# A change to a kernel

A Trainium2 kernel in raw Bass. Each change is traced through the code before it is run; then its result is given, and at the end why.

## The inputs

From the reference program:

~~~python
kernel_name = 'mk_hybrid_d1_jaxref_r8_8713a9'
~~~

The reference program's inputs, by name, type and shape:

~~~text
L0_attn_a_x: float32 [8, 256, 128]
L0_attn_a_Wq: float32 [128, 128]
L0_attn_a_bq: float32 [128]
L0_attn_a_Wk: float32 [128, 128]
L0_attn_a_bk: float32 [128]
L0_attn_a_Wv: float32 [128, 128]
L0_attn_a_bv: float32 [128]
L0_attn_a_Wo: float32 [128, 128]
L0_attn_a_bo: float32 [128]
L0_attn_b_W_K: float32 [16, 64, 128]
L0_attn_b_W_Q: float32 [16, 64, 128]
L0_attn_b_W_V: float32 [16, 64, 128]
L0_attn_b_W_O: float32 [128, 1024]
L0_ffn_centroids: float32 [8, 128]
L0_ffn_ln_g: float32 [8, 128]
L0_ffn_ln_b: float32 [8, 128]
L0_ffn_w1: float32 [8, 512, 128]
L0_ffn_b1: float32 [8, 512]
L0_ffn_w2: float32 [8, 128, 512]
L0_ffn_b2: float32 [8, 128]
~~~

## The kernel

This version passes the check below. Parts that the changes do not touch are left out, as marked.

~~~python
from contextlib import ExitStack
import concourse.bass as bass
from concourse import mybir
F32 = mybir.dt.float32
BF16 = mybir.dt.bfloat16
I32 = mybir.dt.int32
ALU = mybir.AluOpType
ACT = mybir.ActivationFunctionType
AX = mybir.AxisListType
P = 128
NB = 8
L = 256
T = L // P
NT = NB * T
D = 128
EPS = 1e-5
HA = 16
DHA = D // HA
OFFS = ((64, 32, 16, 8, 4, 2, 1, 0), (128, 64, 32, 16, 8, 4, 2, 1, 0))
ISCALE_A = float(DHA) ** -0.5
NU = NT // 4
UL = 4 * P
W_A = P + L
SLOTS = 10
CHUNK = 2 * NB * P
PRODS = 3
PAIRED = (((0, 0), (2, 0), (4, 0), (6, 0)), ((1, 0), (3, 0), (5, 0), (7, 0), (0, 1)))
ROUNDS = NB // 2
NR = T * ROUNDS
RP = 3
HB = 16
DHB = 64
NPAIR = HB // 2
STEPS = NPAIR // 2
RELOAD = ((0, 1), (1, 4), (4, 6), (6, 8))
RING = 4
BLOCKS = 3
MASKED = -1e30
NE = 8
F = 512
FC = F // P
NTOK = NB * L
NSLOT = (NTOK + NE * (P - 1)) // P
NDYN = NSLOT - NE
JMAX = NTOK // P - 1
GT = 4
NG = NT // GT
ROW = 2 * D + 2
WP = F + FC + 2
XR, WR, YR = 8, 4, 4
XS_AT = WR * WP + XR * ROW + 2 * F
SKIP = 4096.0
C_ID, C_BEFORE, C_CAUSAL, C_FIRST, C_UPTO = 0, 128, 256, 384, 392
C_SLOT = C_UPTO + NE * NE
C_NEXT = C_SLOT + NDYN
C_FULL = C_NEXT + NDYN
C_TOKEN = C_FULL + JMAX
C_PART = C_TOKEN + NT
C_REGION = C_PART + 1
C_COLS = C_REGION + GT * NE
def constants():
# ... lines 62 to 76 left out
    c[:, C_REGION:C_REGION + GT * NE] = np.tile(NTOK * e, GT)
    return c
def selections():
    import numpy as np
    r = np.arange(P)
    to = np.zeros((P, 2, 2 * HA), np.float32)
    for i in range(2):
        to[:, i, i * HA:(i + 1) * HA] = r[:, None] // DHA == np.arange(HA)[None]
    back = np.zeros((P, ROUNDS, P), np.float32)
    for k in range(ROUNDS):
        back[:, k] = (r[:, None] % 64 // HA == k) & (r[:, None] % HA == r[None] // DHA)
    return np.concatenate([to.reshape(P, -1), back.reshape(P, -1)], axis=1)
def view(tile, offset, dims, rows=P):
    step = tile[:].ap[0][0]
    return bass.AP(tile, offset, [[step, rows]] + [list(d) for d in dims])
class Own:
    def __init__(self, eng, sem, per):
        self.eng, self.sem, self.per, self.n = eng, sem, per, 0
    def turn(self, b):
        assert self.n in (0, self.per)
        self.base, self.n = b * self.per, 0
    def after(self, ins):
        self.n += 1
        assert self.n <= self.per
        ins.then_inc(self.sem, 1)
        self.eng.wait_ge(self.sem, self.base + self.n)
def need(eng, sem, n):
    if not isinstance(n, int) or n > 0:
        eng.wait_ge(sem, n)
def hybrid_layer(nc, x_in, w_a, wo_a, b_a, bo_a, w_b, wo_b, cent, w1, w2, b2, sel_in, const, out):
    ctx = ExitStack()
    with ctx:
        def sb(name, shape, dt=F32):
            return ctx.enter_context(nc.sbuf_tensor(name, shape, dt))
        def sem(name):
            return ctx.enter_context(nc.semaphore(name))
        def sems(prefix, names):
            return [sem(prefix + n) for n in names.split()]
        ps = ctx.enter_context(nc.psum_tensor("ps", [P, 8 * 512], F32))
        wide = ps
        bank = [ps[:, (5 + i) * 512:(6 + i) * 512] for i in range(3)]
        cst = sb("cst", [P, C_COLS])
# ... lines 119 to 147 left out
        before = sb("before", [P, P], BF16)
# ... lines 149 to 160 left out
        pack = sb("pack", [P, NT * ROW])
# ... lines 162 to 194 left out
        xs_dram = nc.dram_tensor("sorted_in", (NE * NTOK, ROW), F32, kind="Internal").ap()
        x_dram = nc.dram_tensor("after_ffn", (NTOK, D), F32, kind="Internal").ap()
# ... lines 197 to 222 left out
        def loaded(tile, engine, limit):
            return nc.values_load_multi_w_load_instructions(
                tile[0:1, :], engines=[engine], min_val=0, max_val=limit,
                skip_runtime_bounds_check_because="clamped on the chip to this range")[1]
        def landed(k, s, ring, total=NSLOT):
            return 16 * (k * ((total - 1 - s % ring) // ring + 1) + s // ring)
        def wait_all(eng, sem_list, k, total):
            for i, sm in enumerate(sem_list):
                eng.wait_ge(sm, landed(k + 1, i, len(sem_list), total))
        def w1_of(s):
            return (wps, s * WP) if s < NE else (wring[(s - NE) % WR], 0)
# ... lines 234 to 240 left out
        def at(b, j):
            return (b + j // STEPS, j % STEPS)
        def nth(n):
            return n[0] * STEPS + n[1]
        def ok(n):
            return not isinstance(n[0], int) or 0 <= n[0] < NB
        def all_steps(step, lead, tail):
            for i in range(-lead, NB * STEPS + tail):
                step(*at(0, i))
        def group_at(n):
            return divmod(nth(n) - 2 * STEPS - 1, 2 * STEPS)
        def place_of(k, p):
            return p if k == 0 else p % GT // 2 * NB + p // GT * 2 + p % 2
        def p_at(n, x, hh, t):
            return ((n[1] % 2 * 2 + x) * 2 + hh) * BLOCKS * P + t * P
        def m_at(n, x):
            return (n[1] % 2 * 2 + x) * 2 * T
        def some(b):
            return not isinstance(b, int) or 0 <= b < NB
        def least(b, n):
            return b if not isinstance(b, int) else min(b, n)
        def batch_at(place):
            return place % ROUNDS * 2 + place // ROUNDS
        def score_at(t, s):
            return s * P if t == 0 else 4 * 512 - (len(OFFS[1]) - s) * P
        def rest(t):
            return len(OFFS[t])
        def window(t, b, off):
            return b * W_A + P + t * P - off
        def e_bank(i):
            return (4, 6, 2)[i % 3] * 512
        def o_bank(r):
            return r // 2 % 2 * 512
        @block.sync
        def _(sp):
            xv = x_in.rearrange("b (t p) d -> t p b d", p=P)
            xr = xres[:].rearrange("p (n d) -> p n d", d=D)
            def load_x(i):
                sp.dma_start(xr[:, 4 * i:4 * i + 4, :], xv[i // 2][:, i % 2 * 4:i % 2 * 4 + 4, :]).then_inc(in_x[i], 16)
            load_x(0)
            sp.dma_start(cst[:], const).then_inc(in_c, 16)
            load_x(1)
            sp.dma_start(wa[:], w_a).then_inc(in_a, 16)
# ... lines 284 to 295 left out
            sp.dma_start(xs_dram.rearrange("(p n r) d -> p n (r d)", p=P, r=8),
                         view(zero, 0, [[0, NE * NTOK // P // 8], [1, 8 * ROW]])).then_inc(filled, 16)
            def slots(k):
                def load(s):
                    need(sp, f_ys, k * NSLOT + max(s - XR + 1, 0))
                    src = xs_dram[s * NTOK:s * NTOK + P, :] if s < NE else xs_dram[bass.ds(at_r[s - NE], P), :]
                    sp.dma_start(xs[s % XR][:], src).then_inc(f_ld[s % XR], 16)
                def load_w(d):
                    need(sp, f_y, k * NSLOT + (NE + d - WR + 1 if d >= WR else 0))
                    sp.dma_start(wring[d % WR][:], w1[:, bass.ds(at_w[d], WP)]).then_inc(f_wl[d % WR], 16)
                sp.wait_ge(f_sent, (k + 1) * NT * 16)
# ... lines 307 to 328 left out
        def _(pool):
# ... lines 330 to 334 left out
            pool.wait_ge(zeroed, 1)
            for u in range(NU):
                pool.wait_ge(a_ve, u + 1)
                nc.gpsimd.tensor_tensor(rstd[:, 4 * u:4 * u + 4], veps[:, 4 * u:4 * u + 4], mhalf[:, 0:4],
                                        ALU.pow).then_inc(a_rs, 1)
            own = Own(pool, own_sum, 1)
            def add_up(r):
                own.turn(r)
                pool.wait_ge(a_pv, 3 * r + 2)
                need(pool, a_sum, r)
                o = r % RP * 2 * SLOTS * P
                own.after(nc.gpsimd.tensor_tensor(view(sum4, 0, [[4 * P, 2], [1, 4 * P]]),
                                                  view(pv, o, [[SLOTS * P, 2], [1, 4 * P]]),
                                                  view(pv, o + 4 * P, [[SLOTS * P, 2], [1, 4 * P]]), ALU.add))
                need(pool, a_y, r - RP + 1)
                nc.gpsimd.tensor_tensor(view(sum2, r % RP * 4 * P, [[2 * P, 2], [1, 2 * P]]),
                                        view(sum4, 0, [[4 * P, 2], [1, 2 * P]]),
                                        view(sum4, 2 * P, [[4 * P, 2], [1, 2 * P]]), ALU.add).then_inc(a_sum, 1)
            for r in range(NR):
                add_up(r)
            def powers(k, g):
                pool.wait_ge(f_ve, k * NG + g + 1)
                c = 2 * g * GT
                nc.gpsimd.tensor_tensor(rr[:, c:c + 2 * GT], vv[:, c:c + 2 * GT], mhalf[:, 0:2 * GT],
                                        ALU.pow).then_inc(f_rs, 1)
            def dispatch(k, g, tiles=range(GT)):
                n = k * NG + g + 1
                pool.wait_ge(f_row, n)
                pool.wait_ge(f_vh, n)
                pool.wait_ge(f_res, n)
                pool.wait_ge(f_al, n)
                for i in tiles:
                    t = g * GT + i
                    nc.gpsimd.indirect_dma_start(
                        out=xs_dram, out_offset=bass.IndirectOffsetOnAxis(ap=row[:, t:t + 1], axis=0),
                        in_=pack[:, t * ROW:(t + 1) * ROW], in_offset=None).then_inc(f_sent, 16)
            def give_back(k, s, place):
                q = s % YR
                pool.wait_ge(f_ys, k * NSLOT + s + 1)
                nc.gpsimd.indirect_dma_start(
                    out=place, out_offset=bass.IndirectOffsetOnAxis(ap=dest[q][:, 0:1], axis=0),
                    in_=ys[q][:], in_offset=None, bounds_check=NTOK - 1, oob_is_err=False).then_inc(f_st[q], 16)
            pool.wait_ge(filled, 16)
            for g in range(NG):
                powers(0, g)
            for g in range(NG):
                dispatch(0, g)
            for s in range(NSLOT):
                give_back(0, s, x_dram)
            def powers_b(q):
                lo, n = RELOAD[q][0], RELOAD[q][1] - RELOAD[q][0]
                pool.wait_ge(n_ve, q + 1)
                nc.gpsimd.tensor_tensor(view(rstd, lo, [[NB, T], [1, n]]), view(veps, lo, [[NB, T], [1, n]]),
                                        view(mhalf, 0, [[n, T], [1, n]]), ALU.pow).then_inc(n_rs, 1)
            def divide(b, j):
                n = (b, j)
                for x in range(2):
                    pool.wait_ge(b_r, 2 * nth(n) + x + 1)
                    for t in range(T):
                        px = view(pb, p_at(n, x, 0, t), [[BLOCKS * P, 2], [1, (t + 1) * P]])
                        last = nc.gpsimd.tensor_tensor(
                            px, px, view(prec, m_at(n, x) + t * 2, [[1, 2], [0, (t + 1) * P]]), ALU.mult)
                    last.then_inc(b_n, 1)
            def step(b, j):
                n = (b, j)
                divide(b, j)
                if n in ((0, 1), (0, 2)):
                    powers_b(j + 1)
                h, d = group_at(n)
                if 0 <= h < NG - 1 and d == 2:
                    powers(1, h)
                if 0 <= h < NG - 1 and d == 7:
                    dispatch(1, h, [0])
                if 1 <= h and d < GT - 1:
                    dispatch(1, h - 1, [d + 1])
            for i in range(XR):
                pool.wait_ge(f_ld[i], landed(1, i, XR))
            powers_b(0)
            powers_b(1)
            all_steps(step, 0, 0)
            dispatch(1, NG - 2)
            powers(1, NG - 1)
            dispatch(1, NG - 1)
            for s in range(NSLOT):
                give_back(1, s, out.rearrange("b l d -> (b l) d"))
        @block.scalar
        def _(act):
            def turned(u):
                act.wait_ge(a_xT, u + 1)
                need(act, a_proj, 3 * (u - 1))
                nc.scalar.copy(xnT[:, u % 2 * UL:(u % 2 + 1) * UL], bank[0]).then_inc(a_xTs, 1)
            def projected(u, i):
                t, b = u // 2, u % 2 * 4
                rows = [[W_A, 4], [1, P]]
                dst = (view(qT, u * UL, [[P, 4], [1, P]]), view(kT, window(t, b, 0), rows),
                       view(vT, window(t, b, 0), rows))[i]
                act.wait_ge(a_proj, 3 * u + i + 1)
                nc.scalar.activation(dst, view(wide, (6, 7, 4)[i] * 512, [[P, 4], [1, P]]), ACT.Identity,
                                     bias=ba[:, i:i + 1]).then_inc(a_qkv, 1)
            def sum_values():
                act.wait_ge(a_qkv, 3 * NU)
                for b in range(NB):
                    v = vT[:, window(0, b, 0):window(0, b, 0) + L]
                    last = nc.scalar.activation(v, v, ACT.Identity, accum_out=vsum[:, b:b + 1])
                last.then_inc(a_vs, 1)
            def exps_a(t):
                act.wait_ge(a_lm, t + 1)
                e, n = t * SLOTS * P, rest(t) * P
                nc.scalar.activation(ex[:, e + n:e + n + P], smax[:, t * P:(t + 1) * P], ACT.Exp, scale=-ISCALE_A)
                nc.scalar.activation(ex[:, e:e + n], ex[:, e:e + n], ACT.Exp, scale=ISCALE_A).then_inc(a_e, 1)
# ... lines 445 to 447 left out
            nc.scalar.copy(region[:], cst[0:1, C_REGION:C_REGION + GT * NE])
            nc.scalar.copy(causal[:], cst[:, C_CAUSAL:C_CAUSAL + P]).then_inc(in_r, 1)
            turned(0)
            act.wait_ge(in_a, 5 * 16)
            act.wait_ge(zeroed, 1)
            for u in range(NU):
                projected(u, 0)
                projected(u, 1)
                if u + 1 < NU:
                    turned(u + 1)
                projected(u, 2)
            sum_values()
            for t in range(T):
                exps_a(t)
            def residual(k, g):
                n = k * NG + g + 1
                act.wait_ge(f_cf, n)
                for t in range(g * GT, (g + 1) * GT):
                    x = place_of(k, t) * D
                    last = nc.scalar.activation(pack[:, t * ROW + D:t * ROW + 2 * D], xres[:, x:x + D],
                                                ACT.Identity, bias=shift[:, t:t + 1], scale=plus[:, t:t + 1])
                last.then_inc(f_res, 1)
            def turned_v(k, g):
                n = k * NG + g
                act.wait_ge(f_vT, n + 1)
                need(act, f_aff, n)
                nc.scalar.copy(vTt[:], bank[k][:]).then_inc(f_vTs, 1)
            def exps(k, g):
                act.wait_ge(f_am, k * NG + g + 1)
                nc.scalar.activation(ea[:, g * GT:(g + 1) * GT], arg[:, g * GT:(g + 1) * GT],
                                     ACT.Exp).then_inc(f_ea, 1)
            def ffn(k):
                def normed(s):
                    m = k * NSLOT + s
                    tile, c = w1_of(s)
                    act.wait_ge(f_tx, m + 1)
                    need(act, f_h, m - 1)
                    if s >= NE:
                        act.wait_ge(f_wl[(s - NE) % WR], landed(k, s - NE, WR, NDYN) + 16)
                    nc.scalar.activation(xsT[s % 2][:], turned_ps[s % 2][:, 0:P], ACT.Identity,
                                         bias=tile[:, c + F + FC + 1:c + F + FC + 2],
                                         scale=tile[:, c + F + FC:c + F + FC + 1]).then_inc(f_xs, 1)
                def hidden(s):
                    m = k * NSLOT + s
                    tile, b = w1_of(s)
                    act.wait_ge(f_h, m + 1)
                    need(act, f_y, m - 1)
                    for c in (0, 1):
                        last = nc.scalar.activation(hT[s % 2][:, c * P:(c + 1) * P],
                                                    hid_act[s % 2][:, c * P:(c + 1) * P], ACT.Relu,
                                                    bias=tile[:, b + F + c:b + F + c + 1])
                    last.then_inc(f_ha, 1)
                normed(0)
                normed(1)
                for s in range(NSLOT):
                    hidden(s)
                    if s + 2 < NSLOT:
                        normed(s + 2)
            for g in range(NG + 1):
                if g < NG:
                    residual(0, g)
                    turned_v(0, g)
                if g > 0:
                    exps(0, g - 1)
            act.wait_ge(in_f, 4 * 16)
            ffn(0)
            def exp_b(n, x):
                act.wait_ge(b_mx, 2 * nth(n) + x + 1)
                for hh in range(2):
                    for t in range(T):
                        o, m = p_at(n, x, hh, t), m_at(n, x) + t * 2 + hh
                        c = (2 * x + hh) * 512 + t * P
                        last = nc.scalar.activation(pb[:, o:o + (t + 1) * P], wide[:, c:c + (t + 1) * P], ACT.Exp,
                                                    bias=nmax[:, m:m + 1], accum_out=psum[:, m:m + 1])
                last.then_inc(b_e, 1)
            def copy_p(n, x, hh):
                act.wait_ge(b_t, 4 * nth(n) + 2 * x + 2 - hh)
                need(act, b_pv, nth(n))
                c = (2 * x + hh) * BLOCKS * P
                nc.scalar.copy(pT[:, c:c + BLOCKS * P], bank[hh][:, 0:BLOCKS * P]).then_inc(b_pa, 1)
            def step(b, j):
                n, n1 = (b, j), at(b, j + 1)
# ... lines 530 to 539 left out
                if 0 <= h < NG - 1 and d == 3:
                    turned_v(1, h)
                    residual(1, h)
                if 0 <= h < NG - 1 and d == 5:
                    exps(1, h)
            act.wait_ge(f_sent, NT * 16)
            all_steps(step, 1, 0)
            residual(1, NG - 1)
            turned_v(1, NG - 1)
            exps(1, NG - 1)
            ffn(1)
        @block.tensor
        def _(pe):
            def turn_xn(u):
                pe.wait_ge(a_xn, u + 1)
                need(pe, a_xTs, u)
                for i in range(4):
                    c = u % 2 * UL + i * D
                    last = nc.tensor.transpose(bank[0][:, i * P:(i + 1) * P], xn[:, c:c + D], ident)
                last.then_inc(a_xT, 1)
            def project(u):
                pe.wait_ge(a_xTs, u + 1)
                for i, dst in enumerate((bank[1], bank[2], jb)):
                    need(pe, a_qkv, 3 * (u - 1) + i + 1)
                    nc.tensor.matmul(dst, wa[:, i * D:(i + 1) * D], xnT[:, u % 2 * UL:(u % 2 + 1) * UL], start=True,
                                     stop=True).then_inc(a_proj, 1)
# ... lines 566 to 577 left out
            def z_at(t):
                return wide[:, t * 512:t * 512 + P]
            def total(t):
                n, e = rest(t), t * SLOTS * P
                pe.wait_ge(a_df, t + 1)
                for s in range(n):
                    last = nc.tensor.matmul(z_at(t), ident, ex[:, e + s * P:e + (s + 1) * P], start=s == 0,
                                            stop=s == n - 1)
                last.then_inc(a_z, 1)
            def expand(i):
# ... lines 588 to 600 left out
                last.then_inc(a_ex, 1)
            def out_a(r):
                t, k = r // ROUNDS, r % ROUNDS
                pe.wait_ge(a_sum, r + 1)
                pe.wait_ge(a_pv, 3 * r + 3)
                if k % 2 == 0:
                    need(pe, a_x, r // 2 - 1)
                    nc.tensor.matmul(wide[:, o_bank(r):o_bank(r) + 512], view(cst, C_ID, [[0, P]], rows=1),
                                     view(bo_r, 0, [[0, 4], [1, D]], rows=1), start=True, stop=False,
                                     skip_group_check=True)
                for j in range(2):
                    o = o_bank(r) + (2 * k + j) % 4 * P
                    q = (r % RP * 2 + j) * 2 * P
                    slots = [sum2[:, q + s * P:q + (s + 1) * P] for s in range(2)]
                    for s in range(8, rest(t) + 1):
                        c = (r % RP * 2 + j) * SLOTS * P + s * P
                        slots.append(pv[:, c:c + P])
                    for i, slot in enumerate(slots):
                        last = nc.tensor.matmul(wide[:, o:o + P], slot, woa[:],
                                                start=False, stop=i == len(slots) - 1,
                                                skip_group_check=True)
                last.then_inc(a_y, 1)
# ... lines 623 to 625 left out
            pe.wait_ge(in_a, 5 * 16)
            for u in range(NU):
                project(u)
                if u + 2 < NU:
                    turn_xn(u + 2)
            for c in range(len(PAIRED[0])):
                score(0, c)
            for c in range(len(PAIRED[1])):
                if c == 3:
                    total(0)
                if c == len(PAIRED[1]) - 1:
                    pe.wait_ge(a_lm, 1)
                score(1, c)
            pe.wait_ge(a_qkv, 3 * NU)
            for i in range(3 * NR):
                expand(i)
                if i >= 8 and i % 3 == 2:
                    out_a((i - 8) // 3)
                if i == 8:
                    total(1)
            out_a(NR - 2)
            out_a(NR - 1)
            def turn_v(k, g):
                pe.wait_ge(f_vh, k * NG + g + 1)
                need(pe, f_vTs, k * NG + g)
                for i in range(GT):
                    t = g * GT + i
                    last = nc.tensor.transpose(bank[k][:, i * P:(i + 1) * P], pack[:, t * ROW:t * ROW + D], ident)
                last.then_inc(f_vT, 1)
            def affinity(k, g):
                pe.wait_ge(f_vTs, k * NG + g + 1)
                for i in range(GT):
                    c = aff_at[k][g] + i * NE
                    last = nc.tensor.matmul(wide[:, c:c + NE], vTt[:, i * P:(i + 1) * P], cent_s[:], start=True, stop=True)
                last.then_inc(f_aff, 1)
            def rank(k, g):
                pe.wait_ge(f_oh, k * NG + g + 1)
                need(pe, f_hs, k * NG + g)
                need(pe, f_row, k * NG + g - 1)
                c = g * GT * NE
                to, at = wide, rank_at[k][g]
                nc.tensor.matmul(to[:, at:at + GT * NE], before[:], onehot[:, c:c + GT * NE], start=True,
                                 stop=False, skip_group_check=True)
                for i in range(GT - 1):
                    nc.tensor.matmul(view(to, at + (i + 1) * NE, [[NE, GT - 1 - i], [1, NE]]), ones_bf[:],
                                     view(onehot, c + i * NE, [[0, GT - 1 - i], [1, NE]]), start=False, stop=False,
                                     skip_group_check=True)
                for h in range(g):
                    nc.tensor.matmul(view(to, at, [[NE, GT], [1, NE]]), ones_bf[:],
                                     view(hsum, h * NE, [[0, GT], [1, NE]]), start=False, stop=False,
                                     skip_group_check=True)
                nc.tensor.matmul(to[:, at:at + GT * NE], ones_bf[0:1, :], region[:], start=False, stop=True,
                                 skip_group_check=True).then_inc(f_rank, 1)
            def totals(k):
                pe.wait_ge(f_hs, (k + 1) * NG)
                for h in range(NG):
                    last = nc.tensor.matmul(wide[:, total_at:total_at + NE], ones_bf[:],
                                            hsum[:, h * NE:(h + 1) * NE], start=h == 0, stop=h == NG - 1)
                last.then_inc(f_total, 1)
            def ffn(k):
                def turn_x(s):
                    m = k * NSLOT + s
                    pe.wait_ge(f_ld[s % XR], landed(k, s, XR) + 16)
                    need(pe, f_xs, m - 1)
                    nc.tensor.transpose(turned_ps[s % 2][:, 0:P], xs[s % XR][:, 0:D],
                                        ident).then_inc(f_tx, 1)
                def hidden(s):
                    m = k * NSLOT + s
                    tile, b = w1_of(s)
                    pe.wait_ge(f_xs, m + 1)
                    need(pe, f_ha, m - 1)
                    need(pe, f_hv, m - 1)
                    for c in range(FC):
                        last = nc.tensor.matmul((hid_act, hid_dve)[c // 2][s % 2][:, c % 2 * P:(c % 2 + 1) * P],
                                                tile[:, b + c * P:b + (c + 1) * P], xsT[s % 2][:], start=True,
                                                stop=True)
                    last.then_inc(f_h, 1)
                def output(s):
                    m = k * NSLOT + s
                    pe.wait_ge(f_ha, m + 1)
                    pe.wait_ge(f_hv, m + 1)
                    need(pe, f_ys, m - 1)
                    for c in range(FC):
                        w = w2s[:, s * F + c * D:s * F + (c + 1) * D] if s < NE else \
                            w2s[:, bass.ds(at_e[s - NE] + c * D, D)]
                        last = nc.tensor.matmul(wide[:, s % 2 * 512:s % 2 * 512 + D], hT[s % 2][:, c * P:(c + 1) * P], w,
                                                start=c == 0, stop=c == FC - 1)
                    last.then_inc(f_y, 1)
                turn_x(0)
                turn_x(1)
                for s in range(NSLOT):
                    hidden(s)
                    if s + 2 < NSLOT:
                        turn_x(s + 2)
                    if s > 0:
                        if s - 1 == NE - 2:
                            pe.wait_ge(f_tab, k + 1)
                            at_e = loaded(own_w2, mybir.EngineType.PE, (NE - 1) * F)
                        output(s - 1)
                output(NSLOT - 1)
            pe.wait_ge(a_x, NU)
            pe.wait_ge(in_r, 1)
            pe.wait_ge(in_f, 4 * 16)
            for g in range(NG + 1):
                if g < NG:
                    turn_v(0, g)
                if g > 0:
                    rank(0, g - 1)
                if g < NG:
                    affinity(0, g)
            totals(0)
            ffn(0)
            def turn_xb(b):
                pe.wait_ge(b_xn, b + 1)
                need(pe, b_pa, 3 * STEPS * b - 6)
                for t in range(T):
                    last = nc.tensor.transpose(bank[1][:, t * P:(t + 1) * P], xn[:, t * D:(t + 1) * D], ident)
                last.then_inc(b_xT, 1)
            def project_qk(n, x):
                need(pe, b_qk, 2 * nth(n) + x)
                if n[1] == 0:
                    pe.wait_ge(b_xTs, n[0] + 1)
                for i in range(2):
                    c = i * HB * DHB + (2 * n[1] + x) * P
                    last = nc.tensor.matmul(jb[:, i * L:(i + 1) * L], wb[:, c:c + P], xnT[:, 0:L], start=True, stop=True)
                last.then_inc(b_j, 1)
            def project_v(n, b, i):
                need(pe, b_z, nth(n))
                need(pe, b_v, nth(n) + 2)
                c = 2 * HB * DHB + i // 2 * 512
                nc.tensor.matmul(bank[2][:], xnT[:, i % 2 * P:(i % 2 + 1) * P], wb[:, c:c + 512], start=True,
                                 stop=True).then_inc(b_vp, 1)
            def out_proj_b(n):
                need(pe, b_z, nth(n))
                if ok(n):
                    pe.wait_ge(b_pd, nth(n) + 1)
                for t in range(T):
                    for p in range(NPAIR):
                        last = nc.tensor.matmul(bank[0][:, t * P:(t + 1) * P], zT[:, p * L + t * P:p * L + (t + 1) * P],
                                                wob[:, p * D:(p + 1) * D], start=p == 0, stop=p == NPAIR - 1)
                last.then_inc(b_o, 1)
            def scores_b(n, x):
                pe.wait_ge(b_qk, 2 * nth(n) + x + 1)
                need(pe, b_e, 2 * nth(n) + x - 1)
                r = (n[1] % 2 * 2 + x) * 2 * L
                for t in range(T):
                    for hh in range(2):
                        rows = slice(hh * DHB, (hh + 1) * DHB)
                        c = (2 * x + hh) * 512 + t * P
                        nc.tensor.matmul(wide[:, c:c + (t + 1) * P], qk[rows, r + t * P:r + (t + 1) * P],
                                         qk[rows, r + L:r + L + (t + 1) * P],
                                         start=t == 0, stop=False, skip_group_check=True)
            def mask_b(x):
                for hh in range(2):
                    last = nc.tensor.matmul(view(wide, (2 * x + hh) * 512, [[2 * P, 2], [1, P]]), id_bf[:],
                                            view(causal, 0, [[0, 2], [1, P]]), start=False, stop=True,
                                            skip_group_check=True)
                last.then_inc(b_s, 1)
# ... lines 784 to 866 left out
        def _(dve):
            def xtile(b, t):
                return xres[:, bass.ds((t * NB + b) * D, D)]
            def statistics(tiles, cols, done):
                for t in tiles:
                    last = nc.vector.bn_stats(stat[:, t * 6:(t + 1) * 6], xres[:, t * D:(t + 1) * D])
                lno.after(last)
                for t in tiles:
                    last = nc.vector.bn_aggr(mv[:, t * 2:(t + 1) * 2], stat[:, t * 6:(t + 1) * 6])
                lno.after(last)
                lo = tiles[0]
                nc.vector.tensor_scalar(view(veps, lo, cols), view(mv, 2 * lo + 1, [[2 * d, n] for d, n in cols]), EPS,
                                        None, ALU.add).then_inc(done, 1)
            lno = Own(dve, own_ln, 100)
            lno.turn(0)
            def norm_a(u):
                dve.wait_ge(a_rs, u + 1)
                need(dve, a_xT, u - 1)
                for i in range(4):
                    n = 4 * u + i
                    c = u % 2 * UL + i * D
                    last = nc.vector.tensor_scalar(xn[:, c:c + D], xres[:, n * D:(n + 1) * D], mv[:, 2 * n:2 * n + 1],
                                                   rstd[:, n:n + 1], ALU.subtract, ALU.mult)
                last.then_inc(a_xn, 1)
# ... lines 891 to 906 left out
            def less_max(t):
                n = rest(t)
                dve.wait_ge(a_s, (len(PAIRED[0]), len(PAIRED[0]) + len(PAIRED[1]))[t])
                m = smax[:, t * P:(t + 1) * P]
                smo.after(nc.vector.tensor_reduce(m, view(wide, score_at(t, 0), [[1, P], [P, n]]), AX.X, ALU.max))
                smo.after(nc.vector.tensor_scalar(m, m, 0.0, None, ALU.max))
                nc.vector.tensor_tensor(view(ex, t * SLOTS * P, [[P, n], [1, P]]),
                                        view(wide, score_at(t, 0), [[P, n], [1, P]]),
                                        view(smax, t * P, [[0, n], [1, P]]), ALU.subtract).then_inc(a_lm, 1)
            def differences(t):
                n, e = rest(t), t * SLOTS * P
                dve.wait_ge(a_e, t + 1)
                all_e = view(ex, e, [[P, n], [1, P]])
                nc.vector.tensor_tensor(all_e, all_e, view(ex, e + n * P, [[0, n], [1, P]]),
                                        ALU.subtract).then_inc(a_df, 1)
            def weights(t):
                n, e = rest(t), t * SLOTS * P
                dve.wait_ge(a_z, t + 1)
                e0 = ex[:, e + n * P:e + (n + 1) * P]
                smo.after(nc.vector.scalar_tensor_tensor(zall[:], e0, float(L), wide[:, t * 512:t * 512 + P], ALU.mult,
                                                         ALU.add))
                smo.after(nc.vector.reciprocal(zinv[:], zall[:]))
                w = view(ex, e, [[P, n + 1], [1, P]])
                nc.vector.tensor_tensor(w, w, view(zinv, 0, [[0, n + 1], [1, P]]), ALU.mult).then_inc(a_w, 1)
            def weigh_values(i):
                r, c = i // 3, i % 3
                t, k = r // ROUNDS, r % ROUNDS
                dve.wait_ge(a_ex, i + 1)
                if c == 0:
                    need(dve, a_y, r - RP + 1)
                for s in (4 * c, 4 * c + 2) if c < 2 else range(8, rest(t) + 1):
                    o, w = r % RP * 2 * SLOTS * P + s * P, e_bank(i) + (s - 4 * c) * P
                    if c < 2:
                        off = OFFS[t][s]
                        last = nc.vector.tensor_tensor(view(pv, o, [[SLOTS * P, 2], [P, 2], [1, P]]),
                                                       view(wide, w, [[512, 2], [P, 2], [1, P]]),
                                                       view(vT, window(t, 2 * k, off),
                                                            [[W_A, 2], [off - OFFS[t][s + 1], 2], [1, P]]), ALU.mult)
                    else:
                        v = view(vsum, 2 * k, [[1, 2], [0, P]]) if s == rest(t) else \
                            view(vT, window(t, 2 * k, OFFS[t][s]), [[W_A, 2], [1, P]])
                        last = nc.vector.tensor_tensor(view(pv, o, [[SLOTS * P, 2], [1, P]]),
                                                       view(wide, w, [[512, 2], [1, P]]), v, ALU.mult)
                last.then_inc(a_pv, 1)
            def residual_a(u):
                r = 2 * u + 1
                dve.wait_ge(a_y, r + 1)
                xu = xres[:, u * UL:(u + 1) * UL]
                nc.vector.tensor_tensor(xu, xu, wide[:, o_bank(r):o_bank(r) + UL], ALU.add).then_inc(a_x, 1)
            def quarter(u):
                dve.wait_ge(in_x[u], 16)
                statistics(range(4 * u, 4 * u + 4), [[1, 4]], a_ve)
            quarter(0)
            for u in range(NU):
                if u + 1 < NU:
                    quarter(u + 1)
                norm_a(u)
            for c in range(4):
                products(0, c)
            products(1, 0)
            products(1, 1)
            less_max(0)
            products(1, 2)
            differences(0)
            products(1, 3)
            products(1, 4)
            weights(0)
            less_max(1)
            dve.wait_ge(a_qkv, 3 * NU)
            dve.wait_ge(a_vs, 1)
            for r in range(NR):
                for c in range(3):
                    weigh_values(3 * r + c)
                if r == 1:
                    differences(1)
                if r == 2:
                    weights(1)
                if r in (3, 5, 7):
                    residual_a((r - 3) // 2)
            fo = Own(dve, own_f, 1000)
            fo.turn(0)
            def experts_of(tile, lo, n):
                return tile[:, lo * NE:(lo + n) * NE].rearrange("p (t e) -> p t e", e=NE)
            def means(k, g):
                lo = g * GT
                for t in range(lo, lo + GT):
                    x = place_of(k, t) * D
                    last = nc.vector.bn_stats(stat[:, t * 6:(t + 1) * 6], xres[:, x:x + D])
                fo.after(last)
                for t in range(lo, lo + GT):
                    last = nc.vector.bn_aggr(fmv[:, t * 2:(t + 1) * 2], stat[:, t * 6:(t + 1) * 6])
                fo.after(last)
            def spread(g):
                lo = g * GT
                var = view(fmv, 2 * lo + 1, [[2, GT]])
                one, two = vv[:, 2 * lo:2 * lo + GT], vv[:, 2 * lo + GT:2 * lo + 2 * GT]
                fo.after(nc.vector.tensor_scalar(one, var, EPS, None, ALU.add))
                fo.after(nc.vector.reciprocal(rv[:, lo:lo + GT], one))
                fo.after(nc.vector.tensor_tensor(var2[:, lo:lo + GT], var, rv[:, lo:lo + GT], ALU.mult))
                nc.vector.tensor_scalar(two, var2[:, lo:lo + GT], EPS, None, ALU.add).then_inc(f_ve, 1)
            def norm(k, g):
                lo = g * GT
                own = slice(lo, lo + GT)
                r1, r2 = rr[:, 2 * lo:2 * lo + GT], rr[:, 2 * lo + GT:2 * lo + 2 * GT]
                dve.wait_ge(f_rs, k * NG + g + 1)
                nc.vector.tensor_tensor(both[:, own], r1, r2, ALU.mult)
                nc.vector.tensor_scalar(plus[:, own], r1, 1.0, None, ALU.add)
                fo.after(nc.vector.scalar_tensor_tensor(shift[:, own], view(fmv, 2 * lo, [[2, GT]]), -1.0, r1,
                                                        ALU.mult, ALU.mult))
                nc.vector.tensor_tensor(root2[:, own], vv[:, 2 * lo + GT:2 * lo + 2 * GT], r2,
                                        ALU.mult).then_inc(f_cf, 1)
                for t in range(lo, lo + GT):
                    x = place_of(k, t) * D
                    last = nc.vector.tensor_scalar(pack[:, t * ROW:t * ROW + D], xres[:, x:x + D],
                                                   fmv[:, 2 * t:2 * t + 1], both[:, t:t + 1], ALU.subtract, ALU.mult)
                last.then_inc(f_vh, 1)
            def choose(k, g):
                lo = g * GT
                own = slice(lo, lo + GT)
                dve.wait_ge(f_aff, k * NG + g + 1)
                aff = view(wide, aff_at[k][g], [[NE, GT], [1, NE]])
                fo.after(nc.vector.tensor_reduce(amax[:, own], aff, AX.X, ALU.max))
                fo.after(nc.vector.tensor_tensor(experts_of(pick, lo, GT), aff, view(amax, lo, [[1, GT], [0, NE]]),
                                                 ALU.is_equal))
                fo.after(nc.vector.tensor_tensor(experts_of(pick2, lo, GT), experts_of(pick, lo, GT),
                                                 view(cst, C_FIRST, [[0, GT], [1, NE]]), ALU.mult))
                fo.after(nc.vector.tensor_reduce(pmax[:, own], experts_of(pick2, lo, GT), AX.X, ALU.max))
                nc.vector.tensor_tensor(experts_of(onehot, lo, GT), experts_of(pick2, lo, GT),
                                        view(pmax, lo, [[1, GT], [0, NE]]), ALU.is_equal).then_inc(f_oh, 1)
            def count(k, g):
                lo = g * GT
                own = slice(lo, lo + GT)
                dve.wait_ge(f_oh, k * NG + g + 1)
                with nc.allow_low_precision(reason="counts of at most GT, exact in bfloat16"):
                    nc.vector.tensor_reduce(hsum[:, g * NE:(g + 1) * NE], view(onehot, lo * NE, [[1, NE], [NE, GT]]),
                                            AX.X, ALU.add).then_inc(f_hs, 1)
                fo.after(nc.vector.scalar_tensor_tensor(arg[:, own], amax[:, own], -1.0, root2[:, own],
                                                        ALU.mult, ALU.mult))
                nc.vector.tensor_scalar(arg[:, own], arg[:, own], 80.0, None, ALU.min).then_inc(f_am, 1)
            def place(k, g):
                lo = g * GT
                own = slice(lo, lo + GT)
                dve.wait_ge(f_rank, k * NG + g + 1)
                fo.after(nc.vector.tensor_tensor(experts_of(pick, lo, GT), view(wide, rank_at[k][g], [[NE, GT], [1, NE]]),
                                                 experts_of(onehot, lo, GT), ALU.mult))
                fo.after(nc.vector.tensor_reduce(row_f[:, own], experts_of(pick, lo, GT), AX.X, ALU.add))
                nc.vector.tensor_copy(row[:, own], row_f[:, own]).then_inc(f_row, 1)
                dve.wait_ge(f_ea, k * NG + g + 1)
                fo.after(nc.vector.tensor_scalar(pmax[:, own], ea[:, own], 1.0, None, ALU.add))
                nc.vector.reciprocal(view(pack, lo * ROW + 2 * D, [[ROW, GT]]), pmax[:, own]).then_inc(f_al, 1)
            def tables(k):
                dve.wait_ge(f_total, k + 1)
# ... lines 1059 to 1070 left out
                fo.after(nc.vector.tensor_tensor(pa, view(end, 0, [[0, NDYN], [1, NE]]),
                                                 view(cst, C_SLOT, [[1, NDYN], [0, NE]]), ALU.is_le))
                fo.after(nc.vector.tensor_reduce(owner_f[:], pa, AX.X, ALU.add))
                nc.vector.tensor_scalar(own_wp[:], owner_f[:], float(NE - 1), float(WP), ALU.min, ALU.mult)
# ... lines 1075 to 1077 left out
                fo.after(nc.vector.tensor_reduce(first_f[:], pa2, AX.X, ALU.add))
                fo.after(nc.vector.tensor_tensor(first_f[:], first_f[:], cst[:, C_NEXT:C_NEXT + NDYN], ALU.add))
                nc.vector.tensor_scalar(first_r[:], first_f[:], float(NE * NTOK - P), None,
                                        ALU.min).then_inc(f_tab, 1)
                nc.vector.tensor_scalar(skip[:, 0:NE], total_s[:], cst[:, C_PART:C_PART + 1], SKIP, ALU.is_le,
                                        ALU.mult)
                nc.vector.tensor_tensor(step_v[:, 0:NE - 1], total_s[:, 1:NE], total_s[:, 0:NE - 1], ALU.subtract)
# ... lines 1085 to 1089 left out
                fo.after(nc.vector.scalar_tensor_tensor(valid[:], valid[:], total_s[:, 0:1],
                                                        cst[:, C_NEXT:C_NEXT + NDYN], ALU.add, ALU.subtract))
                fo.after(nc.vector.tensor_scalar(skip[:, NE:], valid[:], cst[:, C_PART:C_PART + 1], SKIP, ALU.is_le,
                                                 ALU.mult))
            def ffn(k):
                def before_y(s):
                    q = s % YR
                    dve.wait_ge(f_ld[s % XR], landed(k, s, XR) + 16)
                    need(dve, f_st[q], landed(k, s, YR))
                    t = xs[s % XR]
                    b2e = b2s[:, s * D:(s + 1) * D] if s < NE else b2s[:, bass.ds(at_e[s - NE] // FC, D)]
                    nc.vector.tensor_tensor(dest[q][:], t[:, 2 * D + 1:ROW], skip[:, s:s + 1], ALU.max)
                    fo.after(nc.vector.scalar_tensor_tensor(t[:, D:2 * D], b2e, t[:, 2 * D:2 * D + 1], t[:, D:2 * D],
                                                            ALU.mult, ALU.add))
                def hidden(s):
                    m = k * NSLOT + s
                    tile, b = w1_of(s)
                    dve.wait_ge(f_h, m + 1)
                    need(dve, f_y, m - 1)
                    for c in (2, 3):
                        last = nc.vector.tensor_scalar(hT[s % 2][:, c * P:(c + 1) * P],
                                                       hid_dve[s % 2][:, (c - 2) * P:(c - 1) * P],
                                                       tile[:, b + F + c:b + F + c + 1], 0.0, ALU.add, ALU.max)
                    last.then_inc(f_hv, 1)
                def finish(s):
                    dve.wait_ge(f_y, k * NSLOT + s + 1)
                    t = xs[s % XR]
                    nc.vector.scalar_tensor_tensor(ys[s % YR][:], wide[:, s % 2 * 512:s % 2 * 512 + D],
                                                   t[:, 2 * D:2 * D + 1], t[:, D:2 * D], ALU.mult,
                                                   ALU.add).then_inc(f_ys, 1)
                for s in range(NSLOT):
                    if s == NE:
                        at_e = loaded(own_w2, mybir.EngineType.DVE, (NE - 1) * F)
                    before_y(s)
                    hidden(s)
                    if s > 0:
                        finish(s - 1)
                finish(NSLOT - 1)
            nc.vector.tensor_copy(view(pack, 2 * D + 1, [[ROW, NT]]), cst[:, C_TOKEN:C_TOKEN + NT])
            dve.wait_ge(a_x, NU - 1)
            for g in range(2):
                means(0, g)
                spread(g)
            residual_a(NU - 1)
            norm(0, 0)
            means(0, 2)
            spread(2)
            norm(0, 1)
            choose(0, 0)
            count(0, 0)
            dve.wait_ge(a_x, NU)
            means(0, 3)
            spread(3)
            place(0, 0)
            norm(0, 2)
            choose(0, 1)
            count(0, 1)
            place(0, 1)
            norm(0, 3)
            choose(0, 2)
            count(0, 2)
            place(0, 2)
            choose(0, 3)
            count(0, 3)
            place(0, 3)
            tables(0)
            ffn(0)
            dve.wait_ge(in_b, 2 * 16)
            nc.vector.tensor_scalar(wb[:, 0:HB * DHB], wb[:, 0:HB * DHB], float(DHB) ** -0.5, None,
                                    ALU.mult).then_inc(b_w, 1)
            def statistics_b(q):
                lo, hi = RELOAD[q]
                dve.wait_ge(in_x[q], 48)
                statistics([t * NB + b for t in range(T) for b in range(lo, hi)], [[NB, T], [1, hi - lo]], n_ve)
            def norm_b(b):
                need(dve, b_xT, b)
                dve.wait_ge(n_rs, 1 if b == 0 else 2 if b < 4 else 3 if b < 6 else 4)
                for t in range(T):
                    last = nc.vector.tensor_scalar(xn[:, t * D:(t + 1) * D], xtile(b, t),
                                                   mv[:, bass.ds((t * NB + b) * 2, 1)],
                                                   rstd[:, bass.ds(t * NB + b, 1)], ALU.subtract, ALU.mult)
                last.then_inc(b_xn, 1)
            def copy_v(n, i):
                dve.wait_ge(b_vp, nth(n) + 3)
                c = (i % 2 * HB + i // 2 * 8) * DHB
                nc.vector.tensor_copy(vb[:, c:c + 8 * DHB], bank[2][:]).then_inc(b_v, 1)
            def copy_xT(b):
                dve.wait_ge(b_xT, b + 1)
                nc.vector.tensor_copy(xnT[:, 0:L], bank[1][:, 0:L]).then_inc(b_xTs, 1)
            def copy_qk(n, x):
                r = (n[1] % 2 * 2 + x) * 2 * L
                dve.wait_ge(b_j, 2 * nth(n) + x + 1)
                nc.vector.tensor_copy(qk[:, r:r + 2 * L], jb).then_inc(b_qk, 1)
            def copy_z(n):
                dve.wait_ge(b_pv, nth(n) + 1)
                c = 2 * n[1] * L
                nc.vector.tensor_copy(zT[:, c:c + 2 * L], bank[2][:]).then_inc(b_z, 1)
            def copy_p(n):
                dve.wait_ge(b_t, 4 * nth(n) + 4)
                nc.vector.tensor_copy(pT[:, 2 * BLOCKS * P:3 * BLOCKS * P], bank[0][:, 0:BLOCKS * P]).then_inc(b_pd, 1)
            def max_b(n, x):
                dve.wait_ge(b_s, 2 * nth(n) + x + 1)
                for t in range(T):
                    m = m_at(n, x) + t * 2
                    last = nc.vector.tensor_reduce(nmax[:, m:m + 2],
                                                   view(wide, x * 1024 + t * P, [[512, 2], [1, (t + 1) * P]]),
                                                   AX.X, ALU.max, negate=True)
                last.then_inc(b_mx, 1)
            def invert(n, x):
                dve.wait_ge(b_e, 2 * nth(n) + x + 1)
                m = m_at(n, x)
                nc.vector.reciprocal(prec[:, m:m + 2 * T], psum[:, m:m + 2 * T]).then_inc(b_r, 1)
            def residual_b(b):
                dve.wait_ge(b_o, b + 1)
                xb = bass.AP(xres, b * D, [[NT * D, P], [NB * D, T], [1, D]])
                nc.vector.tensor_tensor(xb, xb, view(wide, 5 * 512, [[D, T], [1, D]]), ALU.add).then_inc(b_x, 1)
# ... lines 1206 to 1263 left out
def kernel(**inputs):
# ... lines 1265 to 1286 left out
    for name, v in laid.items():
        v = np.ascontiguousarray(v)
        arrays["in_" + name] = v
        args.append(nc.dram_tensor("in_" + name, v.shape, mybir.dt.from_np(v.dtype), kind="ExternalInput").ap())
    args.append(nc.dram_tensor("out_0", (NB, L, D), F32, kind="ExternalOutput").ap())
# ... lines 1292 to 1294 left out
~~~

## The check

Each version is built for the chip and then run in the instruction-level simulator with its race detector on. The run must end, and the outputs must be finite and agree with the reference within bounds. A version can fail by a data race, a semaphore race, a deadlock, NaN or inf, wrong values, a read of memory that it has not written, or a refusal by the build. The simulator fills memory that was never written with NaN and refuses most reads of bytes that still belong to an earlier tile.

## Change 1, to the kernel above

~~~diff
--- before.py
+++ after.py
@@ -350,8 +350,6 @@
                 nc.gpsimd.tensor_tensor(view(sum2, r % RP * 4 * P, [[2 * P, 2], [1, 2 * P]]),
                                         view(sum4, 0, [[4 * P, 2], [1, 2 * P]]),
                                         view(sum4, 2 * P, [[4 * P, 2], [1, 2 * P]]), ALU.add).then_inc(a_sum, 1)
-            for r in range(NR):
-                add_up(r)
             def powers(k, g):
                 pool.wait_ge(f_ve, k * NG + g + 1)
                 c = 2 * g * GT
@@ -374,11 +372,19 @@
                 nc.gpsimd.indirect_dma_start(
                     out=place, out_offset=bass.IndirectOffsetOnAxis(ap=dest[q][:, 0:1], axis=0),
                     in_=ys[q][:], in_offset=None, bounds_check=NTOK - 1, oob_is_err=False).then_inc(f_st[q], 16)
+            for r in range(NR):
+                add_up(r)
+                if r == NR - 2:
+                    powers(0, 0)
+            powers(0, 1)
+            powers(0, 2)
             pool.wait_ge(filled, 16)
-            for g in range(NG):
-                powers(0, g)
-            for g in range(NG):
-                dispatch(0, g)
+            dispatch(0, 0)
+            dispatch(0, 1, [0, 1])
+            powers(0, 3)
+            dispatch(0, 1, [2, 3])
+            dispatch(0, 2)
+            dispatch(0, 3)
             for s in range(NSLOT):
                 give_back(0, s, x_dram)
             def powers_b(q):
@@ -503,12 +509,13 @@
                     hidden(s)
                     if s + 2 < NSLOT:
                         normed(s + 2)
-            for g in range(NG + 1):
-                if g < NG:
-                    residual(0, g)
-                    turned_v(0, g)
+            for g in range(NG):
+                residual(0, g)
+                turned_v(0, g)
+                if g == 2:
+                    exps(0, 1)
                 if g > 0:
-                    exps(0, g - 1)
+                    exps(0, g if g > 1 else 0)
             act.wait_ge(in_f, 4 * 16)
             ffn(0)
             def exp_b(n, x):
@@ -644,7 +651,6 @@
                 if i == 8:
                     total(1)
             out_a(NR - 2)
-            out_a(NR - 1)
             def turn_v(k, g):
                 pe.wait_ge(f_vh, k * NG + g + 1)
                 need(pe, f_vTs, k * NG + g)
@@ -723,16 +729,22 @@
                             at_e = loaded(own_w2, mybir.EngineType.PE, (NE - 1) * F)
                         output(s - 1)
                 output(NSLOT - 1)
-            pe.wait_ge(a_x, NU)
+            turn_v(0, 0)
+            out_a(NR - 1)
             pe.wait_ge(in_r, 1)
             pe.wait_ge(in_f, 4 * 16)
-            for g in range(NG + 1):
-                if g < NG:
-                    turn_v(0, g)
-                if g > 0:
-                    rank(0, g - 1)
-                if g < NG:
-                    affinity(0, g)
+            affinity(0, 0)
+            turn_v(0, 1)
+            rank(0, 0)
+            affinity(0, 1)
+            turn_v(0, 2)
+            rank(0, 1)
+            affinity(0, 2)
+            rank(0, 2)
+            turn_v(0, 3)
+            affinity(0, 3)
+            rank(0, 3)
+            pe.wait_ge(a_x, NU)
             totals(0)
             ffn(0)
             def turn_xb(b):
@@ -974,15 +986,6 @@
             less_max(1)
             dve.wait_ge(a_qkv, 3 * NU)
             dve.wait_ge(a_vs, 1)
-            for r in range(NR):
-                for c in range(3):
-                    weigh_values(3 * r + c)
-                if r == 1:
-                    differences(1)
-                if r == 2:
-                    weights(1)
-                if r in (3, 5, 7):
-                    residual_a((r - 3) // 2)
             fo = Own(dve, own_f, 1000)
             fo.turn(0)
             def experts_of(tile, lo, n):
@@ -1125,30 +1128,44 @@
                     if s > 0:
                         finish(s - 1)
                 finish(NSLOT - 1)
-            nc.vector.tensor_copy(view(pack, 2 * D + 1, [[ROW, NT]]), cst[:, C_TOKEN:C_TOKEN + NT])
-            dve.wait_ge(a_x, NU - 1)
-            for g in range(2):
-                means(0, g)
-                spread(g)
-            residual_a(NU - 1)
+            for r in range(NR):
+                for c in range(3):
+                    weigh_values(3 * r + c)
+                if r == 1:
+                    differences(1)
+                if r == 2:
+                    weights(1)
+                if r in (3, 5, 7):
+                    residual_a((r - 3) // 2)
+                if r == 4:
+                    dve.wait_ge(a_x, 1)
+                    means(0, 0)
+                    spread(0)
+                if r == 6:
+                    dve.wait_ge(a_x, 2)
+                    means(0, 1)
+                    spread(1)
             norm(0, 0)
+            dve.wait_ge(a_x, 3)
             means(0, 2)
             spread(2)
+            nc.vector.tensor_copy(view(pack, 2 * D + 1, [[ROW, NT]]), cst[:, C_TOKEN:C_TOKEN + NT])
             norm(0, 1)
             choose(0, 0)
             count(0, 0)
-            dve.wait_ge(a_x, NU)
-            means(0, 3)
-            spread(3)
+            residual_a(NU - 1)
             place(0, 0)
             norm(0, 2)
             choose(0, 1)
             count(0, 1)
             place(0, 1)
-            norm(0, 3)
+            dve.wait_ge(a_x, NU)
+            means(0, 3)
+            spread(3)
             choose(0, 2)
             count(0, 2)
             place(0, 2)
+            norm(0, 3)
             choose(0, 3)
             count(0, 3)
             place(0, 3)
~~~

### Trace

1. Hunks in order.
- Pool: the `add_up` loop moves below the defs. `powers(0, 0)` follows r=6, then `powers(0, 1)` and `powers(0, 2)`, the wait on `filled`, `dispatch(0, 0)`, half of `dispatch(0, 1)`, `powers(0, 3)` and the remainder (`f_ve`, `f_rs`, `f_sent`, `rr`).
- ACT: `exps` is reordered against `residual` and `turned_v` (`f_am`, `f_ea`).
- PE: `out_a(NR - 1)` moves below `turn_v(0, 0)`. The rank/affinity sequence is written out. The wait for `a_x` at NU moves to just before `totals(0)` (bank 5, bank 1, `aff_at`, `rank_at`).
- DVE: the weigh loop moves below the defs and takes in `means`/`spread` of groups 0 and 1. `residual_a(3)`, `means(0, 3)`, `norm(0, 3)` and the token copy move.

2. Names and counts. NB=8, T=2, NT=16, NU=4, NG=4, ROUNDS=4, NR=8. Every moved call sits after its def in the same engine function: `out_a` and `turn_v` on PE, `powers` on Pool, `means`, `spread` and `weigh_values` on DVE. `exps` runs g=0: none; g=1: `exps(0, 0)`; g=2: `exps(0, 1)`, `exps(0, 2)`; g=3: `exps(0, 3)`. The four come once each, in order, so `f_ea` n still means groups below n. `f_ve` is raised 0,1,2,3 and `powers` waits 1,2,3,4. Dispatches cover tiles 0-3, 4-5, 6-7, 8-11, 12-15, so `f_sent` still ends at 16·16. The number of `fo.after` calls is unchanged.

3. Does the start of the chain deadlock? DVE at r=4 raises `f_ve` to 1, at r=6 to 2. Pool does `add_up(6)` on `a_pv` ≥ 20, then `powers(0, 0)` on `f_ve` ≥ 1, already issued by DVE at r=4. `add_up(7)` needs `a_pv` ≥ 23 and `a_y` ≥ 5. Weigh r=7 needs `a_y` ≥ 5 too, and PE has given `out_a(4)` inside its expand loop. At r=7 `residual_a(2)` waits `a_y` ≥ 6, which is `out_a(5)` at i=23. `norm(0, 0)` waits `f_rs` ≥ 1: given. PE's `turn_v(0, 0)` waits `f_vh` ≥ 1 from it, then `out_a(7)` waits `a_sum` ≥ 8 and `a_pv` ≥ 24, neither of which depends on later PE work.

4. Middle of the chain. DVE: `means(0, 2)`, `spread(2)` give `f_ve` 3, so Pool passes `powers(0, 2)`. `norm(0, 1)` takes `f_rs` 2. `choose(0, 0)` takes `f_aff` 1, which PE gives after `out_a(7)`, ACT's `turned_v(0, 0)`, and the waits on `in_r` and `in_f`. `residual_a(3)` takes `a_y` 8. `place(0, 0)` takes `f_rank` 1, for which PE's `turn_v(0, 1)` needs `f_vh` 2, already issued; it also takes `f_ea` 1, behind `residual(0, 1)` and `turned_v(0, 1)`, whose `f_cf` 2 and `f_vT` 2 exist. `norm(0, 2)` takes `f_rs` 3. `choose(0, 1)` and `count(0, 1)` follow; `place(0, 1)` wants `f_rank` 2 (after `turn_v(0, 2)`, `f_vh` 3 given) and `f_ea` 2 (after ACT's g=2 residual, given).

5. End of the chain, the tightest. Pool's `powers(0, 3)` stands behind `dispatch(0, 1, [0, 1])`, which waits for `f_row`, `f_vh`, `f_res`, `f_al` ≥ 2. All come by `place(0, 1)`, earlier on DVE than `norm(0, 3)`. `place(0, 2)` wants `f_ea` 3: ACT runs `exps(0, 2)` ahead of `residual(0, 3)`, and it wants only `f_am` 3 from `count(0, 2)`. It also wants `f_rank` 3: PE runs `rank(0, 2)` ahead of `turn_v(0, 3)`. That swap matters, since `norm(0, 3)` now follows `place(0, 2)`; the new PE and ACT orders match it. Then `norm(0, 3)`, `turn_v(0, 3)`, `affinity(0, 3)`, `rank(0, 3)` run in a line. `totals(0)` waits `a_x` 4, issued long before. No cycle.

6. Does `means` read xres before its residual? `residual_a(0)` runs at r=3 and r=4 has `dve.wait_ge(a_x, 1)`; `residual_a(1)` at r=5 and r=6 waits 2; `residual_a(2)` at r=7 and `a_x` ≥ 3 precedes `means(0, 2)`; `a_x` ≥ NU precedes `means(0, 3)`. `residual_a(u)` writes tiles 4u..4u+3, exactly the group read. ACT's `residual(0, g)` sits behind `f_cf`, hence behind the same waits. While `residual_a(3)` writes tiles 12-15, ACT can only be on groups 0 and 1, other bytes.

7. Is the token column written before dispatch reads it? `norm(0, 0)` raises `f_vh` before the copy, so `f_vh` alone would not cover it. `dispatch(0, 0)` also needs `pool.wait_ge(f_row, n)` and `f_al`, raised later on DVE, whose queue is strict FIFO, with many own-semaphore waits in between. The bytes are therefore in place.

8. Can `turn_v(0, 0)` collide in bank 5? `bank[0]` is bank 5. `e_bank(21)` is bank 4, and `weigh_values(21)` reads it and the next one, bank 5. i=22 uses 6 and 7, i=23 uses 2 and 3. The wait `f_vh` ≥ 1 comes from `norm(0, 0)`, after all weigh reads on DVE and after its own waits. Ordered.

9. Does the transpose between `out_a(6)` and `out_a(7)` spoil the open accumulation? `o_bank(6)` = `o_bank(7)` = bank 1. `out_a(6)` opens with start=True over 512 columns; `out_a(7)` adds with start=False. The Trainium skill's PSUM page says a first matmul clears bits only in the bank it writes, so a transpose into bank 5 leaves bank 1's bits. The sum survives.

10. What lost protection when the `a_x` wait moved? `residual_a(3)` reads bank 1 after `count(0, 0)`, while PE may run `rank(0, 0)` and `affinity(0, 1)`. Bank 0 is done: `residual_a(2)` precedes `norm(0, 0)`. So the only exposed case is an `aff_at[0]` or `rank_at[0]` inside bank 1; the skill warns such a pair raises a collision. The lines that set these offsets are left out. Printed code shows no bank 1 there, and the `totals` and `ffn(0)` writes, where `wide[:, s % 2 * 512...]` is banks 0 and 1, stay behind `a_x` ≥ NU.

11. Rank/affinity against DVE reads. `affinity(g)` still follows `rank(g-1)`, which waits `f_oh` ≥ g, so `choose(g-1)` has read its affinities. `rank(g)` keeps `f_row` ≥ g-1. `vTt` is rewritten only after `f_aff` n, bank 5 only after `f_vTs`. The relative order of ranks and affinities is the old one; only `turn_v(0, 3)` moved past `rank(0, 2)`.

12. Scratch reuse. `means(0, 0)` writes `stat`, `fmv`, `vv`, `rv`, `var2` during the weigh loop. The weigh loop reads `wide`, `vT`, `vsum` and writes `pv`, and `weights(1)` uses `zall`, `zinv`; these are different names. Where the hidden tiles lie is not printed.

13. Weighing. No deadlock, miscount or early read appears in the printed lines. The riskiest new access is PE writing affinities and ranks while `residual_a(3)` still reads bank 1, resting on unseen offsets; nothing printed places them there. For bank 5 the closing line is `pe.wait_ge(f_vh, k * NG + g + 1)`. The forecast is a pass.

Verdict before the run: it passes the check (chance of passing: 80 in 100).

### Result

The version passed the check. It also gave the right result on a Trainium2 chip.

## Why change 1 passed

A near version deadlocked:

~~~text
DeadlockException: Deadlock detected!
simulate(): machine quiescent with 21 timeline(s) still parked — deadlock:
  core 0 I-1245: parked on SemWait { wait: SyncWait { sync_type: semaphore, id: 136, ant_name: Some("f_cf"), wait_mode: sem_ge_imm, wait_value: Some(4), wait_reg: None }, receive_overhead_ns: 8 }
  core 0 I-2636: parked on SemWait { wait: SyncWait { sync_type: semaphore, id: 137, ant_name: Some("f_vh"), wait_mode: sem_ge_imm, wait_value: Some(4), wait_reg: None }, receive_overhead_ns: 12 }
[cut]
~~~

From that version to this one:

~~~diff
--- before.py
+++ after.py
@@ -510,10 +510,11 @@
                     if s + 2 < NSLOT:
                         normed(s + 2)
-            for g in range(NG + 1):
-                if g < NG:
-                    residual(0, g)
-                    turned_v(0, g)
+            for g in range(NG):
+                residual(0, g)
+                turned_v(0, g)
+                if g == 2:
+                    exps(0, 1)
                 if g > 0:
-                    exps(0, g - 1)
+                    exps(0, g if g > 1 else 0)
             act.wait_ge(in_f, 4 * 16)
             ffn(0)
~~~

The change moves `norm(0, 3)` on DVE behind `place(0, 2)`. That is where it could most easily break: `place(0, 2)` executes `dve.wait_ge(f_ea, k * NG + g + 1)`, which is `f_ea` ≥ 3, and only afterwards does `norm(0, 3)` raise `f_cf` and `f_vh` to 4. ACT must therefore give the third `exps` before its fourth `residual`.

The rewritten ACT loop does so. At g = 2 it issues `exps(0, 1)` and then `exps(0, g if g > 1 else 0)`, that is `exps(0, 2)`, and only at g = 3 `residual(0, 3)`. The inputs exist: `count(0, 2)` raises `f_am` to 3 before `place(0, 2)`.

The near version kept `exps(0, g - 1)` after `residual(0, g)`. There ACT stands at `act.wait_ge(f_cf, n)` with n = 4, ahead of `exps(0, 2)`, while DVE waits for `f_ea` 3 ahead of `norm(0, 3)`. The message shows a wait for `f_cf` 4, which fits ACT, and one for `f_vh` 4, likely PE in `turn_v(0, 3)`; the DVE wait is not in the printed part. In the kernel before the change, `norm(0, 3)` preceded `place(0, 2)`, so the old loop was safe.

The rule comes from the code: a wait blocks every later instruction of its engine's stream.

The trace in hindsight. Step 5 decided it: `exps(0, 2)` stands "ahead of `residual(0, 3)`", needs `f_am` 3, and PE's swap of `rank(0, 2)` with `turn_v(0, 3)` "matters, since `norm(0, 3)` now follows `place(0, 2)`". The near version's deadlock is the cycle that the ACT order there avoids. No step of the ordering argument is false; step 12 credits `means(0, 0)` with writing `vv`, `rv` and `var2`, which `spread(0)` writes. Step 10 rested on left-out lines, the values of `aff_at` and `rank_at`; step 12 left open where the hidden tiles lie. The simulator pass shows no conflict that its checks report for either, and the right chip result agrees, but the offsets themselves remain unprinted.

To carry over. When a producer such as `norm(0, 3)` is moved behind a wait on another engine's result, check that this engine issues that result before its own wait on the moved producer, by walking the last loop trips with their semaphore values.
